# A change to a kernel

A Trainium2 kernel in Tile. Each change is traced through the code before it is run; then its result is given, and at the end why.

## The inputs

The reference program's inputs, by name, type and shape:

~~~text
x: float32 [625, 1024]
src: int32 [20000]
dst: int32 [20000]
edge_type_2: int32 [20000]
L0_gnn_ln_weight: float32 [1024]
L0_gnn_W_rel: float32 [2, 1024, 286]
L0_gnn_W_root: float32 [1024, 286]
L0_gnn_conv_bias: float32 [286]
L0_gnn_wo_weight: float32 [286, 1024]
L0_ffn_rW: float32 [1024, 8]
L0_ffn_rb: float32 [8]
L0_ffn_W1: float32 [8, 1024, 256]
L0_ffn_b1: float32 [8, 256]
L0_ffn_W2: float32 [8, 256, 1024]
L0_ffn_b2: float32 [8, 1024]
L0_ffn_sW1: float32 [2, 1024, 256]
L0_ffn_sb1: float32 [2, 256]
L0_ffn_sW2: float32 [2, 256, 1024]
L0_ffn_sb2: float32 [2, 1024]
~~~

## The kernel

This version passes the check below. Parts that the changes do not touch are left out, as marked.

~~~python
from contextlib import ExitStack
import concourse.bass as bass
import concourse.tile as tile
from concourse import mybir
from concourse._compat import with_exitstack
from concourse.masks import make_identity
F32 = mybir.dt.float32
F16 = mybir.dt.float16
BF16 = mybir.dt.bfloat16
I32 = mybir.dt.int32
I16 = mybir.dt.int16
AF = mybir.ActivationFunctionType
ALU = mybir.AluOpType
AX = mybir.AxisListType
N = 625
D = 1024
E = 20000
R = 2
F = 286
H = 256
NE = 8
NS = 2
TP = 125
NT = N // TP
# ... lines 25 to 41 stand in the diff
NM2 = NH2 + 1
NQ = NJ - NM2
YB = 1024
HS = 64
QS = 32
NM = 5
FK = 96
NFK = 3
HK = H // 128
LN_EPS = 1e-5
T5_EPS = 1e-6
@with_exitstack
def dense_kernel(
    ctx: ExitStack,
    tc: tile.TileContext,
    x: bass.AP,
    src: bass.AP,
    dst: bass.AP,
    edge_type: bass.AP,
    ln_w: bass.AP,
    W_rel: bass.AP,
    W_root: bass.AP,
    conv_bias: bass.AP,
    wo: bass.AP,
    rW: bass.AP,
# ... lines 67 to 76 left out
):
    nc = tc.nc
    const = ctx.enter_context(tc.tile_pool(name="const", bufs=1))
    big = ctx.enter_context(tc.tile_pool(name="big", bufs=1))
    small = ctx.enter_context(tc.tile_pool(name="small", bufs=3))
    rows = ctx.enter_context(tc.tile_pool(name="rows", bufs=3))
    wts = ctx.enter_context(tc.tile_pool(name="wts", bufs=2))
    psum = ctx.enter_context(tc.tile_pool(name="psum", bufs=1, space=bass.MemoryType.PSUM))
    def ps_acc(name):
        return psum.tile([128, 512], F32, tag="acc", name=name, bufs=5)
    def ps_mm(name):
        return psum.tile([128, 512], F32, tag="mm", name=name, bufs=3)
    def bcast_rows(v, parts):
        return bass.AP(tensor=v.tensor, offset=v.offset, ap=[[0, parts], [1, v.shape[0]]])
    src_i = const.tile([EP, EC], I32, name="src_i")
    dst_i = const.tile([EP, EC], I32, name="dst_i")
    ety_i = const.tile([EP, EC], I32, name="ety_i")
    nc.sync.dma_start(src_i, src.rearrange("(p c) -> p c", p=EP))
    nc.scalar.dma_start(dst_i, dst.rearrange("(p c) -> p c", p=EP))
    nc.sync.dma_start(ety_i, edge_type.rearrange("(p c) -> p c", p=EP))
# ... lines 97 to 113 left out
    gnn = ExitStack()
    gbig = gnn.enter_context(tc.tile_pool(name="gbig", bufs=1))
    oneh = gnn.enter_context(tc.tile_pool(name="oneh", bufs=5))
    grow = gnn.enter_context(tc.tile_pool(name="grow", bufs=2))
    wg = gbig.tile([128, KD, R + 1, F], F32, name="wg")
    for r in range(R):
        nc.scalar.dma_start(wg[:, :, r, :], W_rel[r].rearrange("(k p) f -> p k f", p=128))
    nc.scalar.dma_start(wg[:, :, R, :], W_root.rearrange("(k p) f -> p k f", p=128))
# ... lines 122 to 133 left out
    KEYS = R * N
    iota = const.tile([128, KEYS], F16, name="iota")
    nc.gpsimd.iota(iota, pattern=[[1, KEYS]], base=0, channel_multiplier=0,
                   allow_small_or_imprecise_dtypes=True)
# ... lines 138 to 140 left out
    nc.gpsimd.iota(lower, pattern=[[1, NE], [-1, NE]], base=0, channel_multiplier=0,
                   allow_small_or_imprecise_dtypes=True)
    nc.vector.tensor_scalar(lower, lower, 0.0, None, op0=ALU.is_gt)
    srcf = const.tile([EP, EC], F32, name="srcf")
    nc.vector.tensor_copy(srcf, src_i)
    key = const.tile([EP, EC], F32, name="key")
    nc.vector.scalar_tensor_tensor(key, ety_i, float(N), dst_i, op0=ALU.mult, op1=ALU.add)
    def rsqrt(v, scale, eps, name):
        c = small.tile([TP, 4], F32, tag="rsq", name=name)
        nc.vector.tensor_scalar(c[:, 0:1], v, scale, eps, op0=ALU.mult, op1=ALU.add)
        nc.scalar.activation(c[:, 1:2], c[:, 0:1], AF.Sqrt)
        nc.vector.reciprocal(c[:, 2:3], c[:, 1:2])
        nc.vector.scalar_tensor_tensor(c[:, 3:4], c[:, 2:3], c[:, 0:1], c[:, 2:3],
                                       op0=ALU.mult, op1=ALU.mult)
        nc.vector.tensor_scalar(c[:, 3:4], c[:, 3:4], -0.5, 1.5, op0=ALU.mult, op1=ALU.add)
# ... lines 156 to 158 left out
    def layernorm(row, h, name):
        st = small.tile([TP, 2, 6], F32, tag="st", name=name + "s")
        for s in range(2):
            nc.vector.bn_stats(st[:, s, :], row[:, s * 512 : (s + 1) * 512])
# ... lines 163 to 165 left out
        nc.vector.tensor_scalar(h, row, mv[:, 0:1], rstd, op0=ALU.subtract, op1=ALU.mult)
# ... lines 167 to 172 left out
    def norms(t):
        h = rows.tile([TP, D], F32, tag="h", name=f"h_{t}")
        layernorm(xh[:, t, :], h, f"ln1_{t}")
        hn = grow.tile([TP, D], F32, tag="hn", name=f"hn_{t}", bufs=1)
# ... lines 177 to 179 left out
        nc.scalar.activation(hn, h, AF.Copy, scale=r2)
        nc.vector.tensor_add(xh[:, t, :], xh[:, t, :], h)
        hns[t] = hn
    nT = big.tile([128, KD, N], F32, tag="actT", name="nT")
    def to_columns(t, row, colT, scaled):
        for g in range(2):
            p = ps_mm(f"p_t{g}_{t}")
            pv = p[:, : 4 * TP].rearrange("p (k n) -> p k n", k=4)
            for k in range(4):
                at = (4 * g + k) * 128
                nc.tensor.transpose(pv[:, k, :], row[:, at : at + 128], ident[:TP, :TP])
            o = colT[:, 4 * g : 4 * g + 4, t * TP : (t + 1) * TP]
            if scaled:
                w = vT[:, 4 * g : 4 * g + 4][:, :, None].to_broadcast([128, 4, TP])
                nc.vector.tensor_mul(o, pv, w)
            else:
                nc.scalar.copy(o, pv)
    CT = gbig.tile([128, NM, KEYS], F32, name="CT")
    PASSES = [(0, 418), (418, 418), (836, KEYS - 836)]
    def count_pass(i, between):
        c0, cn = PASSES[i]
        accs = [ps_acc(f"cnt_{i}_{m}") for m in range(NM)]
        for c in range(EC):
            oh_s = oneh.tile([EP, NM * 128], F16, tag="oh_s", name=f"ohs_{i}_{c}")
            nc.vector.tensor_scalar(oh_s, iota[:EP, : NM * 128], srcf[:, c : c + 1], None,
                                    op0=ALU.is_equal)
            oh_k = oneh.tile([EP, 418], F16, tag="oh_k", name=f"ohk_{i}_{c}")
            nc.vector.tensor_scalar(oh_k[:, :cn], iota[:EP, c0 : c0 + cn], key[:, c : c + 1], None,
                                    op0=ALU.is_equal)
            for m in range(NM):
                nc.tensor.matmul(accs[m][:, :cn], oh_s[:, m * 128 : (m + 1) * 128], oh_k[:, :cn],
                                 start=(c == 0), stop=(c == EC - 1))
            between(c)
        for m in range(NM):
            if m % 2:
                nc.vector.tensor_copy(CT[:, m, c0 : c0 + cn], accs[m][:, :cn])
            else:
                nc.scalar.copy(CT[:, m, c0 : c0 + cn], accs[m][:, :cn])
    P = gbig.tile([128, NM, R, F + 1], F32, name="P")
    nc.gpsimd.memset(P[:, :, :, F : F + 1], 1.0)
    agg = gbig.tile([TP, NT, F], F32, name="agg")
    rows_of = [min(128, N - 128 * m) for m in range(NM)]
    def project():
        for m in range(NM):
            n = rows_of[m]
            for r in range(R):
# ... lines 226 to 229 left out
                nc.scalar.copy(P[:n, m, r, :F], p[:n, :F])
        for d in range(NT):
            p = ps_mm(f"p_root_{d}")
            for k in range(KD):
                nc.tensor.matmul(p[:TP, :F], nT[:, k, d * TP : (d + 1) * TP], wg[:, k, R, :],
                                 start=(k == 0), stop=(k == KD - 1))
            nc.vector.tensor_add(agg[:, d, :], p[:TP, :F], cb)
    def aggregate(d, r):
        p = ps_mm(f"p_agg_{d}_{r}")
        at = r * N + d * TP
        for m in range(NM):
            n = rows_of[m]
            nc.tensor.matmul(p[:TP, : F + 1], CT[:n, m, at : at + TP], P[:n, m, r, :],
# ... lines 243 to 246 left out
        nc.vector.scalar_tensor_tensor(agg[:, d, :], p[:TP, :F], inv[:, 1:2], agg[:, d, :],
                                       op0=ALU.mult, op1=ALU.add)
    els = {}
    def elu(d):
        z = agg[:, d, :]
        lo = grow.tile([TP, F], F32, tag="lo", name=f"lo_{d}")
        nc.vector.tensor_scalar(lo, z, 0.0, None, op0=ALU.min)
        nc.scalar.activation(lo, lo, AF.Exp)
        el = grow.tile([TP, NFK * FK], F32, tag="el", name=f"el_{d}", bufs=3)
        nc.vector.memset(el[:, F:], 0.0)
        nc.vector.tensor_scalar(el[:, :F], z, 0.0, None, op0=ALU.max)
        nc.vector.scalar_tensor_tensor(el[:, :F], lo, -1.0, el[:, :F], op0=ALU.add, op1=ALU.add)
        els[d] = el
    h2s = {}
    def output_proj(d):
# ... lines 262 to 266 left out
        nc.scalar.copy(eT, pv)
        for s in range(2):
            cols = slice(s * 512, (s + 1) * 512)
            p = ps_acc(f"p_y_{d}_{s}")
# ... lines 271 to 278 left out
    def between0(c):
        t, at = divmod(c, EC // NT)
# ... lines 281 to 292 left out
    h2T = big.tile([128, KD, N], F32, tag="actT", name="h2T")
# ... lines 294 to 308 left out
    gnn.close()
    hid = ctx.enter_context(tc.tile_pool(name="hid", bufs=2))
# ... lines 311 to 313 left out
    wT = const.tile([NS + NE, N], F32, name="wT")
    def route():
        full = [TP, NT, NE, NE]
        other = gates[:, :, None, :].to_broadcast(full)
        own = gates[:, :, :, None].to_broadcast(full)
# ... lines 319 to 322 left out
        nc.vector.tensor_mul(equal, equal, lower[:, None, :, :].to_broadcast(full))
# ... lines 324 to 331 left out
        nc.vector.tensor_sub(ex, gates, top[:, :, None].to_broadcast(wide))
# ... lines 333 to 339 left out
        nc.vector.tensor_mul(w[:, :, NS:], ex, inv[:, :, None].to_broadcast(wide))
    def output_biases():
# ... lines 342 to 347 left out
        for d in range(NT):
            for s in range(2):
                cols = slice(s * 512, (s + 1) * 512)
                p = ps_acc(f"p_b2_{d}_{s}")
# ... lines 352 to 355 left out
    CUTS = ((0, 313), (313, N))
    def expert_in(i):
        w1, _ = loaded[i]
        hT = hid.tile([128, HK, N], F32, tag="hT", name=f"hT_{i}")
# ... lines 360 to 368 left out
    def expert_out(i, store):
        _, w2 = loaded[i]
        for d in range(NT):
            for s in range(2):
                cols = slice(s * 512, (s + 1) * 512)
                p = ps_acc(f"p_o_{i}_{d}_{s}")
# ... lines 375 to 377 left out
                nc.vector.scalar_tensor_tensor(xh[:, d, cols], p[:TP, :], w[:, d, i : i + 1],
                                               xh[:, d, cols], op0=ALU.mult, op1=ALU.add)
# ... lines 380 to 392 left out
def sparse_kernel(
    ctx: ExitStack,
    tc: tile.TileContext,
    flag,
    x: bass.AP,
    src: bass.AP,
    dst: bass.AP,
    edge_type: bass.AP,
    ln_w: bass.AP,
    W_rel: bass.AP,
    W_root: bass.AP,
    conv_bias: bass.AP,
    wo: bass.AP,
    rW: bass.AP,
    rb: bass.AP,
    W1: bass.AP,
    b1: bass.AP,
    W2: bass.AP,
    b2: bass.AP,
    sW1: bass.AP,
    sb1: bass.AP,
    sW2: bass.AP,
    sb2: bass.AP,
    out: bass.AP,
):
    nc = tc.nc
    def pool(stack, name, bufs=1, side="left", **kw):
        return stack.enter_context(tc.tile_pool(name=name, bufs=bufs, side=side,
# ... lines 421 to 435 stand in the diff
    gbig = pool(gnn, "gbig")
    gsum = pool(gnn, "gsum")
    rows = pool(gnn, "rows", NT)
    grow = pool(gnn, "grow", 2)
    cnts = ExitStack()
    cbig = pool(cnts, "cbig")
    crow = pool(cnts, "crow", 2)
    front = ExitStack()
    fbig = pool(front, "fbig", side="right")
    oneh = pool(front, "oneh", 8, side="right")
    PARTS = (slice(0, 112), slice(112, TP))
    EH = EC // 2
    rows_i = {}
    for name, v, eng in (("ety", edge_type, nc.sync), ("dst", dst, nc.scalar), ("src", src, nc.sync)):
        ti = fbig.tile([EH, 2 * EP], I32, name=f"{name}_i")
        eng.dma_start(ti, v.rearrange("(c p) -> c p", p=2 * EP))
        rows_i[name] = ti
    NV = KD + (NS + NE) * HK
    vec = fbig.tile([NV, 128], F32, name="vec")
    lnw = fbig.tile([KD, 128], F32, name="lnw")
    nc.scalar.dma_start(lnw, ln_w.rearrange("(k p) -> k p", p=128))
    xh = gsum.tile([128, NT, D], F32, name="xh")
    wg = fbig.tile([128, KD, R + 1, F], F32, name="wg")
    def load_x(t, n):
        nc.sync.dma_start(xh[:, t : t + n, :], bass.AP(tensor=x.tensor, offset=x.offset + t * TP * D,
                                                       ap=[[D, 128], [TP * D, n], [1, D]]))
    def load_w(r, w):
        nc.sync.dma_start(wg[:, :, r, :], w.rearrange("(k p) f -> p k f", p=128))
    load_x(0, 1)
    load_w(R, W_root)
    load_x(1, 1)
    load_x(2, 2)
    for r in PARTS:
        nc.sync.dma_start(xh[r, NT - 1, :], x[(NT - 1) * TP + r.start : (NT - 1) * TP + r.stop, :])
    for r in range(R):
# ... lines 471 to 483 stand in the diff
        nc.gpsimd.memset(sixteenth[:, t : t + 1], 16.0 ** -t)
    mask = const.tile([TP, NT], I32, name="mask")
    for m in range(NT):
        nc.gpsimd.memset(mask[:, m : m + 1], 15 << 4 * m)
    lower = const.tile([TP, NE, NE], F32, name="lower")
    nc.gpsimd.iota(lower, pattern=[[1, NE], [-1, NE]], base=0, channel_multiplier=0,
                   allow_small_or_imprecise_dtypes=True)
    below = const.tile([TP, TP], F16, name="below")
    nc.gpsimd.iota(below, pattern=[[1, TP]], base=0, channel_multiplier=-1,
                   allow_small_or_imprecise_dtypes=True)
    it = const.tile([TP, 128], F16, name="it")
    nc.gpsimd.iota(it, pattern=[[1, 128]], base=0, channel_multiplier=0,
                   allow_small_or_imprecise_dtypes=True)
    tid = const.tile([TP, 2, NT], F16, name="tid")
    nc.gpsimd.iota(tid, pattern=[[YB, 2], [TP, NT]], base=1, channel_multiplier=1,
                   allow_small_or_imprecise_dtypes=True)
    nt = 2 * NH2 + NQ
    kt = const.tile([1, 3, nt], F32, name="kt")
    nc.gpsimd.memset(kt, 4096.0)
    for half in range(2):
        for i, (step, base) in enumerate(((1, NQ), (2, half), (2, 0))):
            nc.gpsimd.iota(kt[:, i, half * NH2 : (half + 1) * NH2], pattern=[[step, NH2]], base=base,
                           channel_multiplier=0, allow_small_or_imprecise_dtypes=True)
    nc.gpsimd.iota(kt[:, 0, 2 * NH2 :], pattern=[[1, NQ]], base=0, channel_multiplier=0,
                   allow_small_or_imprecise_dtypes=True)
    kq = const.tile([1, 4], F32, name="kq")
    nc.gpsimd.iota(kq, pattern=[[1, 4]], base=0, channel_multiplier=0, allow_small_or_imprecise_dtypes=True)
    nc.vector.memset(onec, 1.0)
    epsc = {}
    for i, eps in enumerate((LN_EPS, T5_EPS)):
# ... lines 514 to 530 left out
        nc.gpsimd.tensor_add(join, join, ident[:, QC * i : QC * (i + 1)])
    bd = dram.tile([3, NS + NE, D], F32, name="bd")
    nc.gpsimd.dma_start(bd[:, :NS, :], bass.AP(tensor=sb2.tensor, offset=sb2.offset,
                                               ap=[[0, 3], [D, NS], [1, D]]))
    nc.gpsimd.dma_start(bd[:, NS:, :], bass.AP(tensor=b2.tensor, offset=b2.offset,
                                               ap=[[0, 3], [D, NE], [1, D]]))
    b23 = const.tile([3 * QC, D], BF16, name="b23")
    def bias_parts():
        b2x = io.tile([3 * QC, D], F32, tag="io", name="b2x")
        nc.vector.memset(b2x, 0.0)
        for j in range(3):
            nc.gpsimd.dma_start(b2x[j * QC : j * QC + 3 * (NS + NE)], bd.rearrange("i e d -> (i e) d"))
        b2h = rt.tile([3 * QC, D], BF16, name="b2h")
        for j in range(3):
            with tc.issue_after(named.ins):
                nc.vector.tensor_copy(b2h, b2x)
            nc.scalar.copy(b23[j * QC : (j + 1) * QC], b2h[j * QC : (j + 1) * QC])
            if j < 2:
                nc.vector.tensor_sub(b2x, b2x, b2h)
    rw_t = const.tile([128, KD, QC], F32, name="rw_t")
    nc.vector.memset(rw_t[:, :, NE:], 0.0)
    nc.gpsimd.dma_start(rw_t[:, :, :NE], rW.rearrange("(k p) e -> p k e", p=128))
    wo_t = gbig.tile([128, 2, D], F32, name="wo_t")
    FL = F - 256
    nc.sync.dma_start(wo_t, wo[:256].rearrange("(t p) m -> p t m", p=128))
# ... lines 556 to 568 stand in the diff
            for j in range(2):
                nc.tensor.transpose(pv[:, a, j, :], rowf[:, a, j * EP : (j + 1) * EP], ident[:EH, :EH])
        wide = [EP, EH, 2, 2]
        def column(v):
            return v.rearrange("p (c j) b -> p c j b", j=2)
        def pairs(v):
            return v.rearrange("p j c -> p c j")[:, :, :, None].to_broadcast(wide)
        with tc.issue_after(table.ins):
            nc.scalar.copy(column(cols[:, KW_]), pairs(pv[:, 1]))
        q = fbig.tile([EP, 3, 2, EH], F32, name="q")
        nc.vector.tensor_scalar(q[:, 0], pv[:, 0], -float(TP // 2), 1.0 / TP, op0=ALU.add, op1=ALU.mult)
        nc.vector.tensor_scalar(q[:, 1], q[:, 0], ROUND, -ROUND, op0=ALU.add, op1=ALU.add)
        nc.vector.scalar_tensor_tensor(q[:, 2], q[:, 1], -float(TP), pv[:, 0], op0=ALU.mult, op1=ALU.add)
        nc.scalar.copy(column(cols[:, SP_]), pairs(q[:, 2]))
        return nc.vector.tensor_scalar(column(cols[:, VV_].bitcast(I16)), pairs(q[:, 1]), 4096.0, 7168.0,
                                       op0=ALU.mult, op1=ALU.add)
    flagf = const.tile([1, 2], F32, name="flagf")
    deg = const.tile([TP, R * NT], F32, name="deg")
    def check():
        p = ps_mm("p_deg")
        nc.tensor.matmul(p[:1, : R * NT], onec[:TP], deg, start=True, stop=True)
        nc.vector.tensor_reduce(flagf[:, 0:1], p[:1, : R * NT], axis=AX.X, op=ALU.add)
        nc.vector.tensor_scalar(flagf[:, 0:1], flagf[:, 0:1], float(E), None, op0=ALU.not_equal)
    def rsqrt(v, eps, name, n=1):
        c = small.tile([TP, 4, NT], F32, tag="rsq", name=name)
        c = [c[:, i, :n] for i in range(4)]
        with ExitStack() as order:
            if n == 2:
                order.enter_context(tc.issue_after(second[1].ins))
            nc.scalar.activation(c[3], v, AF.Sqrt, bias=epsc[eps])
        nc.vector.reciprocal(c[0], c[3])
        nc.vector.scalar_tensor_tensor(c[1], v, eps, c[0], op0=ALU.add, op1=ALU.mult)
        nc.vector.scalar_tensor_tensor(c[2], c[1], -0.5, c[0], op0=ALU.mult, op1=ALU.mult)
        r = small.tile([TP, NT], F32, tag="rsqo", name=name + "o")[:, :n]
        nc.vector.scalar_tensor_tensor(r, c[2], 1.5, c[0], op0=ALU.add, op1=ALU.mult)
        return r
    def layernorm(row, h, name):
        st = small.tile([TP, 2, 6], F32, tag="st", name=name + "s")
        for s in range(2):
            nc.vector.bn_stats(st[:, s, :], row[:, s * 512 : (s + 1) * 512])
# ... lines 609 to 611 left out
        nc.vector.tensor_scalar(h, row, mv[:, 0:1], rstd, op0=ALU.subtract, op1=ALU.mult)
    vT = const.tile([128, NV], F32, name="vT")
    lT = const.tile([128, KD], F32, name="lT")
    def transpose_lnw():
        p = ps_mm("p_lnw")
        nc.tensor.transpose(p[:, :KD], lnw, ident[:KD, :KD])
        nc.scalar.copy(lT, p[:, :KD])
# ... lines 619 to 626 left out
    def stats(t):
# ... lines 628 to 633 left out
        last = nc.vector.tensor_scalar(neg, mv[:, t, 0:1], -1.0, None, op0=ALU.mult)
        h = rows.tile([TP, D], F32, tag="h", name=f"h_{t}")
        with ExitStack() as order:
            if t == 1:
                order.enter_context(tc.issue_after(evicted[0].ins))
            moved = nc.scalar.activation(h, xh[:TP, t, :], AF.Identity, bias=neg)
        if t == 1:
            second.extend((last, moved))
        hs[t] = h
        return last
# ... lines 644 to 648 left out
        nc.vector.tensor_mul(ms[:, :n], var, rstd[:, a:b])
        nc.vector.tensor_mul(ms[:, :n], ms[:, :n], rstd[:, a:b])
        r = rsqrt(ms[:, :n], T5_EPS, f"t5_{a}", n)
        nc.vector.tensor_mul(sc2[:, 0, a:b], r, rstd[:, a:b])
        nc.vector.tensor_mul(sc2[:, 1, a:b], sc2[:, 0, a:b], sixteenth[:, a:b])
    def add_h(t):
        nc.vector.scalar_tensor_tensor(xh[:TP, t, :], hs[t], rstd[:, t : t + 1], xh[:TP, t, :],
                                       op0=ALU.mult, op1=ALU.add)
    evicted, second = [], []
    nT = fbig.tile([128, KD, N], F32, name="nT")
    def to_columns(t, row, colT, scaled):
        for g in range(2):
            p = ps_mm(f"p_t{g}_{t}")
            pv = p[:, : 4 * TP].rearrange("p (k n) -> p k n", k=4)
            for k in range(4):
                at = (4 * g + k) * 128
                nc.tensor.transpose(pv[:, k, :], row[:, at : at + 128], ident[:TP, :TP])
            o = colT[:, 4 * g : 4 * g + 4, t * TP : (t + 1) * TP]
            if scaled and g:
                v = nc.vector.tensor_mul(o, pv, lT[:, 4:8][:, :, None].to_broadcast([128, 4, TP]))
            elif scaled:
                for k in range(4):
                    a = nc.scalar.activation(o[:, k, :], pv[:, k, :], AF.Copy, scale=lT[:, k : k + 1])
            else:
# ... lines 673 to 704 stand in the diff
                return v.rearrange("p g (a b) -> p g a b", b=2)
# ... lines 706 to 735 stand in the diff
        nc.gpsimd.memset(P[:, m, :, 0, F:], 16.0 ** -m)
    agg = gbig.tile([TP, NT, F], F32, name="agg")
    def project(i):
        r, m = divmod(i, NT)
        r = (r - 1) % (R + 1)
        p = ps_acc(f"p_pr_{m}_{r}")
        for k in range(KD):
            nc.tensor.matmul(p[:TP, :F], nT[:, k, m * TP : (m + 1) * TP], wg[:, k, r, :],
                             start=(k == 0), stop=(k == KD - 1))
        if r < R:
            rest = crow.tile([TP, F], F32, tag="rest", name=f"rest_{m}_{r}")
            nc.scalar.activation(rest, p[:TP, :F], AF.Copy, scale=sc2[:, 1, m : m + 1])
            parts = [P[:, m, r, i, :F] for i in range(3)]
            for i in range(2):
                nc.scalar.copy(parts[i], rest)
                nc.vector.tensor_sub(parts[2] if i else rest, rest, parts[i])
        else:
            nc.vector.scalar_tensor_tensor(agg[:, m, :], p[:TP, :F], sc2[:, 0, m : m + 1], cb,
# ... lines 754 to 760 stand in the diff
                                 start=(m == 0 and i == 0), stop=(m == NT - 1 and i == 2))
        nc.scalar.copy(deg[:, R * d + r : R * d + r + 1], p[:TP, F : F + 1])
        inv = small.tile([TP, 2], F32, tag="inv", name=f"inv_{d}_{r}")
        nc.vector.tensor_scalar(inv[:, 0:1], p[:TP, F : F + 1], 1.0, None, op0=ALU.max)
        nc.vector.reciprocal(inv[:, 1:2], inv[:, 0:1])
        nc.vector.scalar_tensor_tensor(agg[:, d, :], p[:TP, :F], inv[:, 1:2], agg[:, d, :],
                                       op0=ALU.mult, op1=ALU.add)
    els = {}
    def elu(d):
        z = agg[:, d, :]
        lo = grow.tile([TP, F], F32, tag="lo", name=f"lo_{d}")
        nc.vector.tensor_scalar(lo, z, 0.0, None, op0=ALU.min)
        nc.scalar.activation(lo, lo, AF.Exp)
        el = grow.tile([TP, 256 + 2 * QC], F32, tag="el", name=f"el_{d}", bufs=2)
        nc.vector.memset(el[:, 256:], 0.0)
        nc.vector.tensor_scalar(el[:, :F], z, 0.0, None, op0=ALU.max)
        nc.vector.scalar_tensor_tensor(el[:, :F], lo, -1.0, el[:, :F], op0=ALU.add, op1=ALU.add)
        nc.scalar.copy(el[:, 256 + QC : F + QC], el[:, 256:F])
        els[d] = el
    eTs = {}
    def elu_columns(d):
        p = ps_mm(f"p_elT_{d}")
        pv = p[:, : 3 * TP].rearrange("p (k n) -> p k n", k=3)
        eT = grow.tile([128, 3, TP], F32, tag="eT", name=f"eT_{d}", bufs=NT)
        for k in range(3):
            n = min(128, 256 + 2 * QC - k * 128)
            nc.tensor.transpose(pv[:n, k, :], els[d][:, k * 128 : k * 128 + n], ident[:TP, :TP])
        nc.scalar.copy(eT[:, :2], pv[:, :2])
        nc.scalar.copy(eT[: 2 * QC, 2], pv[: 2 * QC, 2])
        eTs[d] = eT
    h2s = {}
    def output_proj(d):
        eT = eTs[d]
        ps = [ps_acc(f"p_y_{d}_{s}") for s in range(2)]
# ... lines 795 to 811 left out
    def warm(n):
        for _ in range(n):
            nc.tensor.matmul(scrap[:, :128], iota, iota, start=True, stop=True)
    scrap = ps_acc("scrap")
    warm(24)
    behind = edge_columns()
    transpose_lnw()
    warm(40)
    ahead = stats(0)
    after = {c: [] for c in range(EC)}
    def at(c, f, *args):
        after[c].append((f, args))
    for t, (c0, c1) in enumerate(((0, 3), (4, 9), (13, 19), (16, 22), (20, 26))):
        if t:
            at(c0, stats, t)
        at(c1, to_columns, t, None, nT, True)
    zero = fbig.tile([128, D], F32, name="zero")
    def clear():
        nc.gpsimd.memset(zero, 0.0)
        for a in range(2):
            to = bass.AP(tensor=yt.tensor, offset=yt.offset + (a * YB + 1) * D, ap=[[D, 128], [128 * D, NT], [1, D]])
            nc.sync.dma_start(to, zero[:, None, :].to_broadcast([128, NT, D]))
    at(50, clear)
    at(30, transpose_vec)
    at(6, scales, 0, 2)
    at(18, scales, 2, 4)
    at(21, scales, 4, NT)
    for i, c in enumerate((7, 15, 21, 24, 28, *range(34, 72, 8), *range(74, 114, 9))):
# ... lines 840 to 850 stand in the diff
                args = (args[0], hs[args[0]], *args[2:])
# ... lines 852 to 857 stand in the diff
        for e in es:
            nc.sync.dma_start(w1a[:, e], W1[e].rearrange("(k p) h -> p k h", p=128))
    load_w1(range(2))
    sh_in = ExitStack()
    for s in range(NT + 2):
        if s == 0:
            for r in range(R):
                aggregate(NT - 1, r)
            elu(NT - 1)
            check()
            cnts.close()
            rt = pool(sh_in, "rt", side="right")
            shi = pool(sh_in, "shi", side="right")
            sw1 = shi.tile([128, NS, KD, H], F32, name="sw1")
            for i in range(NS):
                nc.sync.dma_start(sw1[:, i], sW1[i].rearrange("(k p) h -> p k h", p=128))
            load_w1(range(2, NE))
# ... lines 875 to 882 stand in the diff
    hid = pool(ctx, "hid")
    io = pool(ctx, "io", 3)
    w2a = pool(ctx, "w2a").tile([128, NE, HK, D], F32, name="w2a")
    for e in range(NE):
        nc.sync.dma_start(w2a[:, e], W2[e].rearrange("(k p) d -> p k d", p=128))
    CUTS = ((0, 313), (313, N))
    gT = rt.tile([128, 2, TP], F32, name="gT")
    gates = const.tile([TP, NT, NE], F32, name="gates")
    def gate():
        p = ps_mm("p_gate")
        last = NT - 1
        for at in range(2):
            for k in range(KD // (3 * at + 1)):
                for i in range(4):
                    c, t = (2 * i + k, last) if at else (k, i)
                    nc.tensor.matmul(p[QC * i : QC * (i + 1), at * TP : (at + 1) * TP], rw_t[:, c, :],
                                     h2T[:, c, t * TP : (t + 1) * TP], start=(k == 0),
                                     stop=(k == KD // (3 * at + 1) - 1))
            nc.vector.tensor_scalar(gT[:, at, :], p[:, at * TP : (at + 1) * TP], rb_t[:, at : at + 1], None,
                                    op0=ALU.add)
        p = ps_mm("p_gr")
        nc.tensor.transpose(p[:TP, :128], gT[:, 0, :], ident)
        nc.tensor.matmul(p[:TP, 128 : 128 + QC], gT[:, 1, :], join, start=True, stop=True)
        pv = p[:TP, : NT * QC].rearrange("p (t e) -> p t e", t=NT)
        nc.vector.tensor_copy(gates, pv[:, :, :NE])
    w = const.tile([TP, NT, NS + NE], F32, name="w")
    wT = hid.tile([3 * QC, N], BF16, name="wT")
    sel = const.tile([TP, NT, NE], F16, name="sel")
    wide = [TP, NT, NE]
    def route():
        full = [TP, NT, NE, NE]
        other = gates[:, :, None, :].to_broadcast(full)
        own = gates[:, :, :, None].to_broadcast(full)
# ... lines 916 to 920 left out
        nc.vector.tensor_mul(equal, equal, lower[:, None, :, :].to_broadcast(full))
        nc.vector.tensor_add(above, above, equal)
        cnt = const.tile(wide, F32, name="cnt")
        nc.vector.tensor_reduce(cnt, above, axis=AX.X, op=ALU.add)
        nc.vector.tensor_scalar(sel, cnt, 1.5, None, op0=ALU.is_lt)
# ... lines 926 to 928 left out
        nc.vector.tensor_sub(ex, gates, top[:, :, None].to_broadcast(wide))
# ... lines 930 to 936 left out
        nc.vector.tensor_mul(w[:, :, NS:], ex, inv[:, :, None].to_broadcast(wide))
    shT = hid.tile([128, NS, HK, N], F32, name="shT")
    def shared_in(i, t):
        b = KD + i * HK + t
        for a, z in CUTS:
            p = ps_acc(f"p_sh_{i}_{t}_{a}")
# ... lines 943 to 947 left out
    tok = const.tile([128, NJ], I32, name="tok")
    row = const.tile([128, NJ], I32, name="row")
    ej = const.tile([1, nt + 4], I32, name="ej")
    def slots():
        nc.vector.tensor_scalar(below, below, 0.0, None, op0=ALU.is_gt)
        ones = const.tile([TP, TP], F16, name="ones")
# ... lines 954 to 959 left out
        for t in range(NT - 1):
            nc.tensor.matmul(rank[:, t + 1 :, :], ones,
                             sel[:, t][:, None, :].to_broadcast([TP, NT - 1 - t, NE]),
# ... lines 963 to 966 left out
        ti = const.tile([TP, 4, NE], I32, name="ti")
        nc.vector.tensor_scalar(ti[:, 3], q[:TP, :NE], float(QS - 1), None, op0=ALU.add)
# ... lines 969 to 974 left out
        for i, s in enumerate((1, 2, 4)):
# ... lines 976 to 979 left out
        sh = const.tile([TP, 2], I32, name="sh")
# ... lines 981 to 984 left out
        nc.vector.tensor_scalar(taken[:, 1:2], taken[:, 0:1], -128.0, float(NJ * 128), op0=ALU.mult, op1=ALU.add)
        own = const.tile([TP, 5, NE], F32, name="own")
        nc.vector.tensor_scalar(own[:, 0], whole, 128.0, None, op0=ALU.mult)
        nc.vector.scalar_tensor_tensor(own[:, 1], half, float(HS), own[:, 0], op0=ALU.mult, op1=ALU.add)
        nc.vector.scalar_tensor_tensor(own[:, 2], base_q, float(QS), own[:, 1], op0=ALU.mult, op1=ALU.subtract)
        nc.vector.tensor_scalar(own[:, 2], own[:, 2], float(NH2 * 128), None, op0=ALU.add)
        nc.vector.scalar_tensor_tensor(own[:, 3], base_h, float(HS), own[:, 0], op0=ALU.mult, op1=ALU.subtract)
        nc.vector.tensor_scalar(own[:, 4], base_w, 128.0, float(NM2 * 128), op0=ALU.mult, op1=ALU.add)
# ... lines 993 to 995 left out
        nc.vector.tensor_tensor(pos, rank, own[:, 2][:, None, :].to_broadcast(wide), op=ALU.add)
        for i in range(2):
            inside = const.tile(wide, F32, name=f"inside_{i}")
            nc.vector.tensor_tensor(inside, rank, own[:, 1 - i][:, None, :].to_broadcast(wide), op=ALU.is_lt)
            nc.vector.tensor_mul(inside, inside, own[:, 3 + i][:, None, :].to_broadcast(wide))
            nc.vector.tensor_add(pos, pos, inside)
        gone = const.tile(wide, F32, name="gone")
        nc.vector.scalar_tensor_tensor(gone, pos, float(NJ * 128), taken[:, 1:2, None].to_broadcast(wide),
                                       op0=ALU.is_ge, op1=ALU.mult)
        nc.vector.tensor_sub(pos, pos, gone)
        m = const.tile([TP, 2, NT, NE], F32, name="m")
        nc.vector.scalar_tensor_tensor(m[:, 0], pos, -4096.0, sel, op0=ALU.add, op1=ALU.mult)
# ... lines 1008 to 1012 left out
        nc.vector.tensor_tensor(m, m, ab[:, :, :, None].to_broadcast(both_), op=ALU.is_equal)
        nc.vector.tensor_mul(m, m, w[:, None, :, NS:].to_broadcast(both_))
        nc.vector.tensor_reduce(wab, m, axis=AX.X, op=ALU.add)
        nc.vector.tensor_scalar(ab[:, 0], ab[:, 0], 4096.0, None, op0=ALU.add)
        full = const.tile([TP, 2, NT], I32, name="full")
        nc.vector.tensor_copy(full, ab)
        col = const.tile([TP, 2, NT], I32, name="col")
# ... lines 1020 to 1028 left out
        nc.vector.tensor_scalar(tid, tid, over[:, 4:5], None, op0=ALU.mult)
        pc = const.tile([TP, 2, 2, NT], F16, name="pc")
        nc.vector.tensor_copy(pc[:, 0], full)
        nc.vector.tensor_copy(pc[:, 1], col)
        oh = rt.tile([TP, 2, NT, 128], F16, name="oh")
        oj = const.tile([TP, 2, NT, NJ], F16, name="oj")
        q = ps_mm("p_tok")
        for a in range(2):
            nc.vector.tensor_tensor(oh[:, a], it[:, None, :].to_broadcast([TP, NT, 128]),
                                    pc[:, 0, a][:, :, None].to_broadcast([TP, NT, 128]), op=ALU.is_equal)
            nc.vector.tensor_tensor(oj[:, a], it[:, None, :NJ].to_broadcast([TP, NT, NJ]),
                                    pc[:, 1, a][:, :, None].to_broadcast([TP, NT, NJ]), op=ALU.is_equal)
            nc.vector.tensor_mul(oj[:, a], oj[:, a], tid[:, a, :, None].to_broadcast([TP, NT, NJ]))
# ... lines 1042 to 1047 left out
        nc.vector.tensor_scalar(t[:, 0], q[:, :NJ], float(YB), float(YB), op0=ALU.is_ge, op1=ALU.mult)
        nc.vector.scalar_tensor_tensor(t[:, 1], q[:, :NJ], -1.0, t[:, 0], op0=ALU.add, op1=ALU.subtract)
        named = nc.vector.tensor_scalar(tok, t[:, 1], 0.0, float(N - 1), op0=ALU.max, op1=ALU.min)
        nc.vector.tensor_scalar(t[:, 0], q[:, :NJ], 0.5, 4.0 * YB, op0=ALU.is_lt, op1=ALU.mult)
        nc.vector.tensor_tensor(row, t[:, 0], q[:, :NJ], op=ALU.add)
        for at in (0, NH2):
            k = kt[:, 0, at : at + NH2]
            nc.vector.tensor_tensor(k, k, taken[:1, 0:1].to_broadcast([1, NH2]), op=ALU.subtract)
        ge = const.tile([1, 2, nt, NE], F32, name="ge")
        es = const.tile([1, 2 * nt], F32, name="es")
        for i, end in enumerate((end_w, end_h)):
            nc.vector.tensor_tensor(ge[:, i], end[:1, None, :].to_broadcast([1, nt, NE]),
                                    kt[:, i][:, :, None].to_broadcast([1, nt, NE]), op=ALU.is_le)
        nc.vector.tensor_reduce(es.rearrange("o (a n) -> o a n", a=2), ge, axis=AX.X, op=ALU.add)
        nc.vector.tensor_tensor(kt[:, 2], kt[:, 2], end_h[:1, NE - 1 :].to_broadcast([1, nt]), op=ALU.is_lt)
# ... lines 1063 to 1066 left out
        nc.vector.tensor_tensor(gq, end_q[:1, None, :].to_broadcast([1, 4, NE]),
                                kq[:, :, None].to_broadcast([1, 4, NE]), op=ALU.is_le)
        nc.vector.tensor_reduce(es[:, nt : nt + 4], gq, axis=AX.X, op=ALU.add)
        nc.vector.tensor_scalar(ej, es[:, : nt + 4], float(NE - 1), None, op0=ALU.min)
# ... lines 1071 to 1073 left out
    def weights_T():
        nc.vector.tensor_scalar(w[:, :, NS:], w[:, :, NS:], float(NS), None, op0=ALU.mult)
# ... lines 1076 to 1099 left out
    sh_in.close()
    mid = pool(ctx, "mid")
    hjT = mid.tile([128, NJ, HK, 128], F32, name="hjT")
    xts = ExitStack()
    xt = pool(xts, "xt", 2, side="right")
    _, e_of = nc.values_load_multi_w_load_instructions(
        ej, engines=[mybir.EngineType.PE, mybir.EngineType.Activation], min_val=0, max_val=NE - 1,
        skip_runtime_bounds_check_because="a count of eight ends at most, cut to seven")
# ... lines 1108 to 1114 left out
    def fetch(j):
# ... lines 1116 to 1120 left out
        for g in range(2):
            p = ps_acc(f"p_x{g}_{j}")
# ... lines 1123 to 1129 left out
            else:
                copied = nc.scalar.copy(o, pv)
        xsT[j] = t_
        for jj, a, e in copies.get(j, ()):
            w1m[jj, a] = xt.tile([128, 1, KD, H], F32, tag="w1m", bufs=3, name=f"w1m_{jj}_{a}")
            with tc.issue_after(copied.ins):
                for k in range(0, KD, 2):
                    nc.scalar.copy(w1m[jj, a][:, :, k : k + 2], w1a[:, bass.ds(e, 1), k : k + 2])
# ... lines 1138 to 1168 left out
    xts.close()
    in_w.close()
    late = pool(ctx, "late", side="right")
# ... lines 1172 to 1177 left out
    gat = pool(ctx, "gat", 15, side="right")
    ORDER = (*whole[:3], *range(NM2), *whole[3:])
    w2m = {}
    for j in ORDER:
        for a, _, e in parts(j)[1:]:
            for k in range(HK):
                w2m[j, a, k] = gat.tile([128, D], F32, tag="y", name=f"w2m_{j}_{a}_{k}")
                nc.scalar.copy(w2m[j, a, k][:, None, :], w2a[:, bass.ds(e, 1), k, :])
    sent = []
    for n, j in enumerate(ORDER):
        y = gat.tile([128, D], F32, tag="y", name=f"ys_{j}")
        for s in range(2):
            at = slice(s * 512, (s + 1) * 512)
            p = ps_acc(f"p_yj_{j}_{s}")
# ... lines 1192 to 1198 left out
            else:
                nc.scalar.copy(y[:, at], p)
        sent.append(nc.gpsimd.indirect_dma_start(
            out=yt, out_offset=bass.IndirectOffsetOnAxis(ap=row[:, j : j + 1], axis=0), in_=y, in_offset=None,
# ... lines 1203 to 1213 left out
    def add(*args):
        with ExitStack() as order:
            if added:
                order.enter_context(tc.issue_after(added[-1].ins))
            added.append(nc.vector.scalar_tensor_tensor(*args, op0=ALU.mult, op1=ALU.add))
# ... lines 1219 to 1225 left out
    for d in range(NT):
# ... lines 1227 to 1230 left out
        for at in ((0, 512), (512, D)) if d < NT - 1 else ((0, 512), (512, 768), (768, D)):
            n = at[1] - at[0]
            at = slice(*at)
            p = (ps_mm if banks % 8 > 4 else ps_acc)(f"p_o_{d}_{at.start}")
# ... lines 1235 to 1248 left out
def gnn_ffn_kernel(tc, *args):
    nc = tc.nc
    with tc.tile_pool(name="flags", bufs=1) as flags:
        flag = flags.tile([1, 1], I32, name="flag")
        sparse_kernel(tc, flag, *args)
        off = nc.values_load(flag, min_val=0, max_val=EC * 4 + 1)
        with tc.If(off > 0):
            dense_kernel(tc, *args)
_INS = [
    "x", "src", "dst", "edge_type_2", "L0_gnn_ln_weight", "L0_gnn_W_rel", "L0_gnn_W_root",
# ... lines 1259 to 1261 left out
_OUTS = [((N, D), "float32")]
def kernel(**inputs):
# ... lines 1264 to 1270 left out
    for name in _INS:
        a = _np.ascontiguousarray(inputs[name])
        arrays[f"in_{name}_dram"] = a
        args.append(nc.dram_tensor(f"in_{name}_dram", a.shape, _mybir.dt.from_np(a.dtype), kind="ExternalInput").ap())
    for i, (shape, dtype) in enumerate(_OUTS):
        dt = _mybir.dt.from_np(_np.dtype(dtype))
        args.append(nc.dram_tensor(f"out_{i}_dram", shape, dt, kind="ExternalOutput").ap())
# ... lines 1278 to 1281 left out
~~~

## The check

Each version is built for the chip and then run in the instruction-level simulator with its race detector on. The run must end, and the outputs must be finite and agree with the reference within bounds. A version can fail by a data race, a semaphore race, a deadlock, NaN or inf, wrong values, a read of memory that it has not written, or a refusal by the build. The simulator fills memory that was never written with NaN and refuses most reads of bytes that still belong to an earlier tile. Tile gives a tile its slot at its first write; tiles of one tag take their slots in the order in which the code first writes them, while other ready work may be reordered; a deadlock over slots is found when the kernel is built.

## Change 1, to the kernel above

~~~diff
--- before.py
+++ after.py
@@ -25,17 +25,17 @@
 KD = D // 128
 EP = 125
 EC = E // EP
-WD = 64
-NW = 10
-ND = NW * WD
+WD = 63
+DB = 2
 SH = 313
 PACK = 4096
 ROUND = 1.5 * 2.0**23
+DEG = E // N
 SLACK = 384
-BAND = [
-    (max(0, (EP * c - SLACK) >> 11), min(NW - 1, (EP * c + EP - 1 + SLACK) >> 11))
-    for c in range(EC)
-]
+LOW = [max(0, (EP * c - SLACK) // DEG) for c in range(EC)]
+SPAN = (EP - 1 + 2 * SLACK) // DEG + 2
+GROUPS = (4,) * 4 + (8,) * 18
+assert sum(GROUPS) == EC and LOW[-1] + SPAN >= N
 QC = 32
 NJ = 11
 NH2 = 3
@@ -421,15 +421,16 @@
                                                 reuse_waits="tile", **kw))
     const = pool(ctx, "const")
     small = pool(ctx, "small", 3)
-    psum = ctx.enter_context(tc.tile_pool(name="psum", bufs=1, space=bass.MemoryType.PSUM))
+    banks_of = ExitStack()
+    psum, nacc = [banks_of.enter_context(tc.tile_pool(name="psum", bufs=1, space=bass.MemoryType.PSUM))], [3]
     dram = ctx.enter_context(tc.tile_pool(name="dram", bufs=1, space=bass.MemoryType.DRAM))
     h2d = dram.tile([N, D], F32, name="h2d")
     x1d = dram.tile([N, D], F32, name="x1d")
     yt = dram.tile([2 * YB, D], F32, name="yt")
     def ps_acc(name):
-        return psum.tile([128, 512], F32, tag="acc", name=name, bufs=5)
+        return psum[0].tile([128, 512], F32, tag="acc", name=name, bufs=nacc[0])
     def ps_mm(name):
-        return psum.tile([128, 512], F32, tag="mm", name=name, bufs=3)
+        return psum[0].tile([128, 512], F32, tag="mm", name=name, bufs=3)
     def bcast_rows(v, parts):
         return bass.AP(tensor=v.tensor, offset=v.offset, ap=[[0, parts], [1, v.shape[0]]])
     gnn = ExitStack()
@@ -471,13 +472,10 @@
         load_w(r, W_rel[r])
     ident = const.tile([128, 128], F32, name="ident")
     make_identity(nc, ident)
-    KEYS = R * ND
     iota = fbig.tile([128, 128], F16, name="iota")
     nc.gpsimd.iota(iota, pattern=[[1, 128]], base=0, channel_multiplier=0,
                    allow_small_or_imprecise_dtypes=True)
-    iotk = fbig.tile([128, KEYS], F16, name="iotk")
-    nc.gpsimd.iota(iotk, pattern=[[WD, NW], [ND, R], [1, WD]], base=0, channel_multiplier=0,
-                   allow_small_or_imprecise_dtypes=True)
+    KR = 2 * SPAN
     onec = const.tile([128, 1], F32, name="onec")
     sixteenth = const.tile([TP, NT], F32, name="sixteenth")
     for t in range(NT):
@@ -556,13 +554,23 @@
     wo_r = gbig.tile([2 * QC, 512], F32, name="wo_r")
     for s in range(2):
         nc.sync.dma_start(wo_r[s * QC : s * QC + FL], wo[256:, s * 512 : (s + 1) * 512])
+    low = fbig.tile([EH, 2, 2], F32, name="low")
+    nc.gpsimd.iota(low[:, 0], pattern=[[EP, 2]], base=-SLACK, channel_multiplier=2 * EP,
+                   allow_small_or_imprecise_dtypes=True)
+    nc.vector.tensor_scalar(low[:, 1], low[:, 0], 1.0 / DEG, 0.5 / DEG - 0.5, op0=ALU.mult, op1=ALU.add)
+    nc.vector.tensor_scalar(low[:, 1], low[:, 1], ROUND, -ROUND, op0=ALU.add, op1=ALU.add)
+    nc.vector.tensor_scalar(low[:, 1], low[:, 1], 0.0, 2.0, op0=ALU.max, op1=ALU.mult)
     SP_, KW_, VV_ = range(3)
     cols = fbig.tile([EP, 3, EC, 2], F16, name="cols")
     def edge_columns():
         rowf = fbig.tile([EH, 2, 2 * EP], F32, name="rowf")
+        two = [EH, 2, EP]
+        nc.vector.tensor_tensor(rowf[:, 0].rearrange("c (j p) -> c j p", j=2),
+                                rows_i["ety"].rearrange("c (j p) -> c j p", j=2),
+                                low[:, 1][:, :, None].to_broadcast(two), op=ALU.subtract)
+        nc.vector.scalar_tensor_tensor(rowf[:, 1], rows_i["dst"], float(R), rowf[:, 0],
+                                       op0=ALU.mult, op1=ALU.add)
         nc.vector.tensor_copy(rowf[:, 0], rows_i["src"])
-        nc.vector.scalar_tensor_tensor(rowf[:, 1], rows_i["ety"], float(ND), rows_i["dst"],
-                                       op0=ALU.mult, op1=ALU.add)
         p = ps_mm("p_edge")
         pv = p[:EP, : 2 * EC].rearrange("p (a j c) -> p a j c", a=2, j=2)
         for a in (0, 1):
@@ -673,32 +681,26 @@
                 nc.scalar.copy(o, pv)
         if scaled and t == 0:
             evicted.extend((a, v))
-    CT = cbig.tile([TP, NT, KEYS], BF16, name="CT")
-    def count_out(w, acc):
-        xi = crow.tile([TP, R * WD], I32, tag="xi", name=f"xi_{w}")
-        nc.scalar.activation(xi, acc[:TP, : R * WD], AF.Copy, scale=256.0)
-        five = [TP, NT, R * WD]
-        ct = crow.tile(five, I32, tag="ct", name=f"ct_{w}")
+    CT = cbig.tile([TP, NT, R * N], BF16, name="CT")
+    def count_out(d, n, acc):
+        xi = crow.tile([TP, R * WD], I32, tag="xi", name=f"xi_{d}")[:, : R * n]
+        nc.scalar.activation(xi, acc[:, : R * n], AF.Copy, scale=256.0)
+        five = [TP, NT, R * n]
+        ct = crow.tile([TP, NT, R * WD], I32, tag="ct", name=f"ct_{d}")[:, :, : R * n]
         nc.vector.tensor_tensor(ct, xi[:, None, :].to_broadcast(five),
                                 mask[:, :, None].to_broadcast(five), op=ALU.bitwise_and)
         for r in range(R):
-            o = CT[:, :, r * ND + w * WD : r * ND + (w + 1) * WD]
-            nc.scalar.copy(o, ct[:, :, r * WD : (r + 1) * WD])
-    GROUP = 4
-    groups = []
-    for c in range(EC):
-        if groups and len(groups[-1]) < GROUP and BAND[groups[-1][0]] == BAND[c]:
-            groups[-1].append(c)
-        else:
-            groups.append([c])
+            nc.scalar.copy(CT[:, :, r * N + d : r * N + d + n], ct.rearrange("p t (d r) -> p t d r", r=R)[:, :, :, r])
+    nil = fbig.tile([1, 512], BF16, name="nil")
+    nc.gpsimd.memset(nil, 0.0)
+    MAXG = max(GROUPS)
+    ends = [R * TP * min(DB * (b + 1), NT) for b in range((NT + DB - 1) // DB)]
     def count_windows(between):
-        accs = {}
-        for cs in groups:
-            c0, g = cs[0], len(cs)
-            lo, hi = BAND[c0]
-            kn = (hi - lo + 1) * 128
-            oh_s = oneh.tile([EP, GROUP, 128], F16, tag="oh_s", name=f"ohs_{c0}")
-            oh_k = oneh.tile([EP, GROUP, 256], F16, tag="oh_k", name=f"ohk_{c0}")
+        accs = []
+        c0 = 0
+        for g in GROUPS:
+            oh_s = oneh.tile([EP, MAXG, 128], F16, tag="oh_s", name=f"ohs_{c0}")
+            oh_k = oneh.tile([EP, MAXG, KR], F16, tag="oh_k", name=f"ohk_{c0}")
             def both(what, n):
                 return [EP, g, n // 2, 2], cols[:, what, c0 : c0 + g][:, :, None, :].to_broadcast([EP, g, n // 2, 2])
             def halves(v):
@@ -706,30 +708,38 @@
             order = ExitStack()
             if c0 == 0:
                 order.enter_context(tc.issue_after(ahead.ins))
-            elif c0 == 2 * GROUP:
+            elif c0 == 8:
                 order.enter_context(tc.issue_after(second[0].ins))
+            row = iota[:EP].rearrange("p (a b) -> p a b", b=2)
             shape, key = both(SP_, 128)
-            row = iota[:EP].rearrange("p (a b) -> p a b", b=2)
             os = halves(oh_s[:, :g, :])
             nc.vector.tensor_tensor(os, row[:, None].to_broadcast(shape), key, op=ALU.is_equal)
             nc.vector.tensor_tensor(os, os, both(VV_, 128)[1], op=ALU.mult)
-            shape, key = both(KW_, kn)
-            row = iotk[:EP, lo * 128 : lo * 128 + kn].rearrange("p (a b) -> p a b", b=2)
-            nc.vector.tensor_tensor(halves(oh_k[:, :g, :kn]), row[:, None].to_broadcast(shape), key,
+            shape, key = both(KW_, KR)
+            nc.vector.tensor_tensor(halves(oh_k[:, :g, :]), row[:, None, :SPAN].to_broadcast(shape), key,
                                     op=ALU.is_equal)
             order.close()
-            for i, c in enumerate(cs):
-                for w in range(lo, hi + 1):
-                    first = c == 0 or BAND[c - 1][1] < w
-                    last = c == EC - 1 or BAND[c + 1][0] > w
+            for i in range(g):
+                c = c0 + i
+                a, z = R * LOW[c], R * min(LOW[c] + SPAN, N)
+                for b, end in enumerate(ends):
+                    base = ends[b - 1] if b else 0
+                    f, t = max(a, base), min(z, end)
+                    if f >= t:
+                        continue
+                    first = b == len(accs)
                     if first:
-                        accs[w] = ps_acc(f"cnt_{w}")
-                    nc.tensor.matmul(accs[w][:, : R * WD], oh_s[:, i, :],
-                                     oh_k[:, i, (w - lo) * 128 : (w - lo + 1) * 128],
-                                     start=first, stop=last)
+                        accs.append(psum[0].tile([128, 512], F32, tag="cnt", name=f"cnt_{b}", bufs=2))
+                        nc.tensor.matmul(accs[b], nil[:, :128], nil, start=True, stop=False)
+                    last = c == EC - 1 or R * LOW[c + 1] >= end
+                    nc.tensor.matmul(accs[b][:, f - base : t - base], oh_s[:, i, :], oh_k[:, i, f - a : t - a],
+                                     start=False, stop=last)
                     if last:
-                        count_out(w, accs.pop(w))
+                        for d in range(DB * b, min(DB * (b + 1), NT)):
+                            for h in range(0, TP, WD):
+                                count_out(d * TP + h, min(WD, TP - h), accs[b][:TP, R * (d * TP + h) - base :])
                 between(c)
+            c0 += g
     P = cbig.tile([TP, NT, R, 3, F + 1], BF16, name="P")
     nc.gpsimd.memset(P[:, :, :, :, F:], 0.0)
     for m in range(NT):
@@ -754,7 +764,7 @@
                                            op0=ALU.mult, op1=ALU.add)
     def aggregate(d, r):
         p = ps_mm(f"p_agg_{d}_{r}")
-        at = r * ND + d * TP
+        at = r * N + d * TP
         for m in range(NT):
             for i in range(3):
                 nc.tensor.matmul(p[:TP, : F + 1], CT[:, m, at : at + TP], P[:, m, r, i],
@@ -840,11 +850,12 @@
         at(c, project, i)
     for t in range(NT):
         at(40 + 16 * t, add_h, t)
-    for d, cs in enumerate(((70, 117), (78, 121), (106, 128), (138, 146))):
+    for d, cs in enumerate(((70, 114), (78, 119), (133, 137), (141, 150))):
         for r in range(R):
             at(cs[r], aggregate, d, r)
         at(cs[1], elu, d)
-        at(cs[1] + 8, elu_columns, d)
+        if d < NT - 2:
+            at(cs[1] + 8, elu_columns, d)
     def between(c):
         for f, args in after[c]:
             if f is to_columns:
@@ -852,6 +863,9 @@
             f(*args)
     count_windows(between)
     front.close()
+    banks_of.close()
+    psum[0] = ctx.enter_context(tc.tile_pool(name="psum2", bufs=1, space=bass.MemoryType.PSUM))
+    nacc[0] = 5
     in_w = ExitStack()
     w1a = pool(in_w, "w1a", side="right").tile([128, NE, KD, H], F32, name="w1a")
     def load_w1(es):
@@ -875,8 +889,8 @@
             h2T = shi.tile([128, KD, N], F32, name="h2T")
         if s < NT:
             output_proj(s)
-        if s == 0:
-            elu_columns(NT - 1)
+        if s < 2:
+            elu_columns(NT - 2 + s)
         if 0 <= s - 2 < NT:
             to_columns(s - 2, h2s[s - 2], h2T, False)
     gnn.close()
~~~

### Trace

1. Hunks in order.
 - Constants: `WD` 64→63; `DB`, `DEG`, `LOW`, `SPAN`, `GROUPS` replace `NW`, `ND`, `BAND`.
 - PSUM: pool moves to `banks_of`; `acc` has 3 bufs through `nacc[0]`.
 - `iotk` (fbig) goes, and `KR = 2 * SPAN` arrives.
 - `low` (fbig) and a new key formula in `rowf`.
 - `CT` is [TP, NT, R*N]; `count_out` is rewritten; `nil` is new; tag `cnt` has 2 bufs; `oh_s` and `oh_k` are resized.
 - `aggregate` stride is N; the aggregate and elu schedule changes.
 - `banks_of.close()`, then `psum2` with 5 `acc`.
 - `elu_columns` for tiles 3 and 4 moves to s = 0 and 1.

2. Constants by hand. EC = 160, DEG = 32, and SPAN = 892 // 32 + 2 = 29, so KR = 58. GROUPS sums to 16 + 144 = 160. LOW[159] = 19491 // 32 = 609, and 609 + 29 = 638 ≥ 625. A chunk spans destinations (125c−384)//32 to (125c+508)//32. The difference of 892/32 = 27.9 gives at most 29 values. An edge outside the span matches nothing, so the `deg` sum misses E, `check` sets the flag, and the dense kernel runs. The assert holds.

3. Does `low` equal 2·LOW? The iota gives −384 + 250p + 125j on 80 partitions, which is chunk c = 2p + j. Multiplying by 1/32 and adding 1/64 − 1/2 sends a remainder k/32 to a fraction from −0.484 (k=0) to +0.484 (k=31). Adding and subtracting ROUND therefore gives the floor, with no ties. Then max 0, times 2. For c=4: 116/32 = 3.625, minus 0.484 is 3.141, giving 3, which matches LOW[4] = 3.

4. Key. `rowf[:, 0]` = ety − 2·LOW; `rowf[:, 1]` = 2·dst + that; then `rowf[:, 0]` is overwritten with src. All three are Vector ops on one tracked tile, so Tile orders the write after the read. The broadcast `low[:, 1][:, :, None]` to [80, 2, 125] matches `rows_i["ety"]` split as (j p). Int32 and fp32 inputs are converted to fp32. Keys lie within −1218..1249, exact in fp16. The transposes read `rowf[:, a, j*EP...]` and write `pv[:, a, j, :]`; the writes into `cols` through `column` are in (c j) order, so column 2c+j of `cols` carries chunk 2c+j.

5. One-hots. `halves(oh_k[:, :g, :])` is [125, g, 29, 2]; `row[:, None, :SPAN]` covers iota 0..57 as [125, 1, 29, 2]; `both(KW_, KR)` gives the same shape. `row` is now defined before its first use. For g = 4 only four of the eight groups are written, and `oh_s[:, i, :]` reads only i < g.

6. Matmul ranges: ends = [500, 1000, 1250].
 - c=0: a=0, z=58, b=0 is first, columns 0:58.
 - c=60: LOW=222, z=502, so b=1 is first, with columns 0:2 from `oh_k` 56:58.
 - c=67: LOW=249, b=0 covers 498:500, and R*LOW[68] = 506 ≥ 500 sets last.
 - c=68: a=506, b=0 is skipped.
 - b=1 is last at c=131 (LOW[132] = 503; LOW[131] = 499 covers 998:1000). b=2 is first at c=124 (LOW=472, z=1002).
 - c=159: a=1218, z=1250, width 32, last by `c == EC - 1`.
 Each b is opened once, by `b == len(accs)`, and closed once.

7. Are PSUM elements without a fresh start read or accumulated? `nc.tensor.matmul(accs[b], nil[:, :128], nil, start=True, stop=False)` writes 128 partitions × 512 fp32, one whole bank. The Trainium skill's PSUM page says that `first_mm` clears the bank's bits and overwrites, setting the bits; later flagless matmuls add. `nil` is memset over all 512 columns first, K=1, bf16 on both sides. N = 512 fits the limit. The sub-range matmuls thus add onto zeros, with no second start in that bank. Closed.

8. Banks: acc 3 + mm 3 + cnt 2 = 8. Is there a slot cycle? `cnt_2` needs the slot of `cnt_0`, whose last readers are the `count_out` copies emitted at c=67; the first write of `cnt_2` comes at c=124. Those copies wait only on `crow` slots and matmuls already issued. `project` holds one `acc` at a time, and `scrap` has no later reader printed. No cycle.

9. `count_out`. h is 0 and 63 with n = 63 and 62. b=0, d=1, h=63: start 376, width 124, ending at 500. b=1, d=3, h=63: 2·438−500 = 376, ending at 500. b=2, d=4: 0:126 and 126:250. `ct` is split as (d r) with r minor, matching key 2·dst+ety. Output columns r*625+d..+n tile 0..1249 without a gap. The scale of 256 and the masks suit digits 2^-8·16^m as before. The `ct` and `xi` slices leave a tail that nothing reads. Copies go to SBUF, the PSUM source is read by ScalarE, and the bitwise op takes int32 on both sides.

10. Is `CT` written before each aggregate in program order? Destinations 0..249 are out at c=67; aggregates for d=0,1 come at 70, 78, 114, 119. `project` finishes r=0 at c=66 and r=1 at c=110, so 70 and 114 follow. Destinations 250..499 are out at 131; d=2 is at 133, 137 and d=3 at 141, 150. d=4 is emitted after the loop, when b=2 is out. `between(c)` follows the matmuls and `count_out` of c. Every `CT` column read is written.

11. `el` has 2 bufs. el_0 (114) is transposed at 122, el_1 (119) at 127, el_2 (137) at 145, el_3 (150) at s=0. el_4 is first written at s=0 and takes the slot of el_2, whose reader was emitted at 145. It does not need the slot of el_3. At s=0 `elu_columns(3)` runs, at s=1 `elu_columns(4)`; `output_proj(3)` and `(4)` come at s=3 and 4. eT has 5 bufs. A deadlock was the question here, and the order closes it.

12. Order hooks. `elif c0 == 8`: groups start at 0, 4, 8. `stats(1)` is emitted at c=4, filling `second`; `evicted` is filled at c=3. Both lists are filled before use.

13. Pool swap. All printed tiles of the first PSUM pool have their last printed accesses before `banks_of.close()`. `ps_acc` and `ps_mm` read `psum[0]` when called, so later calls use `psum2` with 5+3 = 8 banks. Old tiles depend on nothing in the new pool. `warm` reads `iota` of the closed `front`, and no printed call follows. PSUM closing before the DRAM pool opened later is out of nesting order but in another memory space.

14. Space. oneh: 8·(2048+928) = 23808 against 24576 bytes. `iotk` frees 2560, `nil` takes 1024 and `low` 16; CT shrinks by 300. No growth. Among printed lines no use of `ND`, `NW`, `BAND` or `iotk` remains; the dense kernel defines its own `KEYS`.

15. Weighing: no fault was found. The riskiest new access is the partial-column accumulation into `accs[b]`, closed by the full-bank `nil` matmul with start=True; next is the changed PSUM pool lifetime. The forecast is a pass.

Verdict before the run: it passes the check (chance of passing: 88 in 100).

### Result

The version passed the check. It also gave the right result on a Trainium2 chip.

## Why change 1 passed

A near version read memory that it had not written, or went out of bounds:

~~~text
RuntimeError: Attempt to read data for sbuf tensor CT_204 (id: 45) accessed memory that's uninitialized
~~~

From that version to this one:

~~~diff
--- before.py
+++ after.py
@@ -851,9 +851,10 @@
     for t in range(NT):
         at(40 + 16 * t, add_h, t)
-    for d, cs in enumerate(((70, 117), (78, 121), (106, 128), (138, 146))):
+    for d, cs in enumerate(((70, 114), (78, 119), (133, 137), (141, 150))):
         for r in range(R):
             at(cs[r], aggregate, d, r)
         at(cs[1], elu, d)
-        at(cs[1] + 8, elu_columns, d)
+        if d < NT - 2:
+            at(cs[1] + 8, elu_columns, d)
     def between(c):
         for f, args in after[c]:
@@ -889,6 +890,6 @@
         if s < NT:
             output_proj(s)
-        if s == 0:
-            elu_columns(NT - 1)
+        if s < 2:
+            elu_columns(NT - 2 + s)
         if 0 <= s - 2 < NT:
             to_columns(s - 2, h2s[s - 2], h2T, False)
~~~

`CT` is the place most easily broken. Counts now stay in PSUM until a whole destination group closes, and only then does `count_out` fill `CT`. With `ends` = [500, 1000, 1250] and `last = c == EC - 1 or R * LOW[c + 1] >= end`, destinations 0 to 249 come out at c=67, 250 to 499 at c=131 (LOW[131]=499, LOW[132]=503) and the rest at c=159.

Aggregates for d=2 read destinations 250 to 374. The near version called them at c=106 and c=128, before any write to those `CT` columns. That matches its message, an uninitialized read of `CT_204`; the message does not name the reader, so the first offender is likely the matmul of `aggregate(2, 0)` at c=106. This version calls them at 133 and 137, d=3 at 141 and 150, and d=4 after the loop. `between(c)` follows the matmuls and `count_out` of the same c. The deciding rule comes from code and message: a read must be traced after its bytes are written, since Tile orders a read only behind writes already traced.

Inside a bank, the matmul with `nil` and `start=True` covers all 512 columns, so each partial-column matmul with `start=False` adds to defined zeros. The skill's PSUM page states that behaviour of the written bits.

The trace in hindsight. Step 10 decided it: it set the group closings at 67 and 131 against aggregates at 133, 137, 141 and 150, exactly the relation the near version broke. Step 7 closed the other main risk, accumulation into part of a bank. The result settles for this build the PSUM pool swap that step 13 argued from printed lines, and the slot order of `cnt` and `el` in steps 8 and 11. Steps 8, 13 and 14 spoke only for printed lines, so use of `scrap`, `iota` or old names in left-out lines was taken on trust.

To carry over. When a change delays the point where an accumulator is copied out, recompute for each group the trip at which it closes and compare that with every scheduled reader of the copied columns, the middle groups included.
